# A change to a kernel

A Trainium2 kernel in raw Bass for eight cores. Each change is traced through the code before it is run; then its result is given, and at the end why.

## The inputs

From the reference program:

~~~python
kernel_name = 'mk_macaron_d1_jaxref_1024_b41fd2'
def setup_inputs(seed: int = 0):
    np.random.seed(seed)
    _w = jnp.asarray
    def _L0_attn_setup():
        import jax, jax.numpy as jnp
        import numpy as np
        D = 1024
        H = 16
        DH = D // H
        B, N = (4, 1024)
        key = jax.random.key(seed)
        k0, k1, k2 = jax.random.split(key, 3)
        x = jax.random.normal(k0, (B, N, D), jnp.float32)
        Wkqv = jax.random.normal(k1, (H, D, 2 * D + DH), jnp.float32) * 0.02
        bkqv = jnp.zeros((H, 2 * D + DH), jnp.float32)
        Wp = jax.random.normal(k2, (D, D), jnp.float32) * 0.02
        bp = jnp.zeros((D,), jnp.float32)
        return {'x': x, 'Wkqv': Wkqv, 'bkqv': bkqv, 'Wp': Wp, 'bp': bp}
    _L0_attn_in = _L0_attn_setup()
    def _L0_ffn_setup():
        import jax, jax.numpy as jnp
        import numpy as np
        DM = 1024
        NEXPERTS = 32
        EXPERTSETS = 4
        EXPERTSIZE = 32
        BATCH, SEQ = (4, 2048)
        key = jax.random.key(seed)
        k0, k1, k2, k3 = jax.random.split(key, 4)
        scale = 0.02
        x = jax.random.normal(k0, (BATCH, SEQ, DM), jnp.float32)
        controller = jax.random.normal(k1, (DM, NEXPERTS, EXPERTSETS), jnp.float32) * scale
        f1 = jax.random.normal(k2, (DM, NEXPERTS, EXPERTSETS, EXPERTSIZE), jnp.float32) * scale
        bias = jnp.zeros((NEXPERTS, EXPERTSETS, EXPERTSIZE), jnp.float32)
        f2 = jax.random.normal(k3, (NEXPERTS, EXPERTSETS, EXPERTSIZE, DM), jnp.float32) * scale
        return {'x': x, 'controller': controller, 'f1': f1, 'bias': bias, 'f2': f2}
    _L0_ffn_in = _L0_ffn_setup()
    _d = {
        "L0_attn_x": _L0_attn_in["x"],
        "L0_attn_Wkqv": _L0_attn_in["Wkqv"],
        "L0_attn_bkqv": _L0_attn_in["bkqv"],
        "L0_attn_Wp": _L0_attn_in["Wp"],
        "L0_attn_bp": _L0_attn_in["bp"],
        "L0_ffn_controller": _L0_ffn_in["controller"],
        "L0_ffn_f1": _L0_ffn_in["f1"],
        "L0_ffn_bias": _L0_ffn_in["bias"],
        "L0_ffn_f2": _L0_ffn_in["f2"],
    }
    _x0 = _d["L0_attn_x"]
    _d["L0_attn_x"] = jax.random.normal(jax.random.fold_in(jax.random.key(seed), 1), (8, 2048, 1024), dtype=_x0.dtype)
    del _x0
    return _d
~~~

## The kernel

This version passes the check below. Parts that the changes do not touch are left out, as marked.

~~~python
import contextlib
import numpy as np
import ml_dtypes
import concourse.bass as bass
import concourse.mybir as mybir
from concourse.bass_utils import run_bass_kernel_spmd
F32 = mybir.dt.float32
BF16 = mybir.dt.bfloat16
AF = mybir.ActivationFunctionType
ALU = mybir.AluOpType
AX = mybir.AxisListType.X
N_CORE = 8
T = 2048
D = 1024
H = 16
NESF = 4096
OF = 2112
NSTEP = 16 * H
ORDER = [3, 15, 0, 14, 1, 13, 2, 12, 4, 11, 5, 10, 6, 9, 7, 8]
def runs(first, n, longest):
    out = []
    for i in range(n):
        if out and (first + i) % 6 and out[-1][1] < longest:
            out[-1][1] += 1
        else:
            out.append([i, 1])
# ... lines 27 to 53 stand in the diff
    return 16 * (4 * (u // 32) + u % 16 // 4 + 1)
def stored(u):
    return 16 * (u // 4 - 3)
def _host_consts():
    bf = ml_dtypes.bfloat16
    p, t = np.arange(128)[:, None], np.arange(128)[None, :]
    ident = np.eye(128, dtype=bf)
# ... lines 61 to 63 left out
    gmask = (p // 32 == np.arange(4)[None, :]).astype(bf)
# ... lines 65 to 67 left out
def build_program():
# ... lines 69 to 75 left out
    bkqv = nc.dram_tensor("bkqv", [H, OF], F32, kind="ExternalInput").ap()
# ... lines 77 to 81 left out
    ctrl = nc.dram_tensor("ctrl", [D, 128], F32, kind="ExternalInput").ap()
# ... lines 83 to 98 left out
    with stk:
        def sem(name):
            return stk.enter_context(nc.semaphore(name))
        s_const = sem("s_const")
        s_ctl = sem("s_ctl")
        s_xa = [sem(f"s_xa{i}") for i in range(4)]
        s_xd = [sem(f"s_xd{i}") for i in range(4)]
        s_so = [sem(f"s_so{i}") for i in range(4)]
# ... lines 107 to 121 stand in the diff
        p_lg = sem("p_lg")
        p_pt = sem("p_pt")
# ... lines 124 to 128 left out
        p_m = sem("p_m")
# ... lines 130 to 135 stand in the diff
        v_pa = sem("v_pa")
        v_var = sem("v_var")
        v_nmi = sem("v_nmi")
        v_lg = sem("v_lg")
        v_bd = sem("v_bd")
# ... lines 141 to 148 left out
        v_m = sem("v_m")
        v_nat = sem("v_nat")
        v_wc = sem("v_wc")
# ... lines 152 to 157 stand in the diff
        a_di = sem("a_di")
        a_in = sem("a_in")
        a_f2 = sem("a_f2")
        a_inv2 = sem("a_inv2")
# ... lines 162 to 167 stand in the diff
        g_bp = sem("g_bp")
        def sb(st, name, shape, dt, **k):
            return st.enter_context(nc.sbuf_tensor(name, shape, dt, **k))
        ident = sb(stk, "ident", [128, 128], BF16)
# ... lines 172 to 174 left out
        gmask = sb(stk, "gmask", [128, 4], BF16)
        pmask = sb(stk, "pmask", [128, 128], BF16)
        spread = sb(stk, "spread", [128, 512], BF16)
        fb = sb(stk, "fb", [128, 32], F32)
# ... lines 179 to 186 stand in the diff
        def bank(b, w=512, off=0):
            return psF[:, 512 * b + off: 512 * b + off + w]
        def pbank(b):
            return bank(b) if b < 6 else psO[:, 512 * (b - 6): 512 * (b - 5)]
        p1 = contextlib.ExitStack()
# ... lines 192 to 201 left out
        lnb = sb(p1, "lnb", [128, 2048], BF16)
        bd = sb(p1, "bd", [128, 1024], BF16)
        ctrl_sb = sb(t1, "ctrl_sb", [128, 1024], F32)
# ... lines 205 to 215 left out
        ln2_fm = sb(rstk, "ln2_fm", [128, 16384], BF16, side="right")
        p2 = contextlib.ExitStack()
# ... lines 218 to 220 left out
        bq_row = sb(p2, "bq_row", [128, 1024], F32)
# ... lines 222 to 224 left out
        stg = sb(p2, "stg", [128, 2048], BF16)
        wv_sb = sb(p2, "wv_sb", [128, 8 * 130], BF16)
        c_sb = sb(p2, "c_sb", [128, H], F32)
        u_sb = sb(p2, "u_sb", [128, 16], F32)
        w_sb = sb(p2, "w_sb", [128, 16], F32)
        t_sb = sb(p2, "t_sb", [128, 32], F32)
        mxv = sb(p2, "mxv", [128, 16], F32)
# ... lines 232 to 238 stand in the diff
        P_sb = [sb(p2, f"P_sb{i}", [128, 2048 if i % 2 else 1024], BF16) for i in range(4)]
        PT_sb = [sb(p2, f"PT_sb{i}", [128, 2048 if i % 2 else 1024], BF16) for i in range(4)]
        bqT_sb = sb(p2, "bqT_sb", [128, 8 * H], F32)
        bkT_sb = sb(p2, "bkT_sb", [128, 8 * H], F32)
# ... lines 243 to 245 left out
        def slot(u):
            return xa[:, 1024 * (u % 4): 1024 * (u % 4 + 1)]
# ... lines 248 to 265 left out
        def f2_evacuated(f, r):
            m = 64 * f + r // 2 + 1
            return (v_f2 if r % 2 else a_f2), m
        def ffn_sync(e, f, src, dst):
            e.dma_start(ctrl_sb[:].rearrange("p (c n) -> p c n", c=8),
                        ctrl.rearrange("(c p) n -> p c n", p=128)).then_inc(s_ctl, 16)
            def load(n):
                u = xa_use(f, 0, n)
                if n >= 4:
                    e.wait_ge(p_t, 2 * (16 * f + n - 3))
                    e.wait_ge(g_ca, 16 * f + n - 3)
                e.dma_start(slot(u), block(src, n)).then_inc(s_xa[u % 4], 16)
            for n in range(4):
                load(n)
            if f == 1:
                for n in range(2):
                    e.wait_ge(v_pa, n + 1)
                    e.dma_start(block(xs2, n), slot(n)).then_inc(s_so[n], 16)
            for n in range(16):
                if f == 1 and n + 2 < 16:
                    e.wait_ge(v_pa, n + 3)
                    e.dma_start(block(xs2, n + 2), slot(n + 2)).then_inc(s_so[(n + 2) % 4], 16)
                if n + 4 < 16:
                    load(n + 4)
            if f == 0:
                e.wait_ge(p_lg, 4)
                e.dma_start(bp_row[:], bp_r[0, :].partition_broadcast(128)).then_inc(s_bp, 16)
# ... lines 293 to 303 stand in the diff
                e.dma_start(block(dst, n), slot(u)).then_inc(s_so[u % 4], 16)
        def sync_program(e):
            e.dma_start(ident32[:], c_ident32).then_inc(s_const, 16)
            e.dma_start(ident[:], c_ident).then_inc(s_const, 16)
            e.dma_start(tie[:], c_tie).then_inc(s_const, 16)
            e.dma_start(gmask[:], c_gmask).then_inc(s_const, 16)
            e.dma_start(pmask[:], c_pmask).then_inc(s_const, 16)
            e.dma_start(spread[:], c_spread).then_inc(s_const, 16)
            e.dma_start(fb[:], fbias_dc).then_inc(s_const, 16)
# ... lines 313 to 338 stand in the diff
                e.wait_ge(s_so[i], stored(60 + i))
        def ffn_pool(e, f):
# ... lines 341 to 344 left out
            def load_f2(i):
                s, dh = i // 2, i % 2
                if i >= 2:
                    e.wait_ge(p_f2, 128 * f + 16 * (i - 1))
                e.dma_start(f2_slot(i).rearrange("p (b d) -> p b d", b=8),
                            f2.rearrange("(s b p) d -> s p b d", s=4, b=8)[
                                s, :, :, 512 * dh: 512 * (dh + 1)]).then_inc(s_f2[i % 2], 16)
            if f == 0:
                e.memset(inner[:], 0.0).then_inc(g_z, 1)
            else:
                e.wait_ge(p_s, SCORES[NSTEP])
                e.dma_start(wp_sb[:].rearrange("p (c d) -> p c d", c=8),
# ... lines 357 to 376 stand in the diff
            e.wait_ge(p_t, 32 * (f + 1))
            e.wait_ge(g_ca, 16 * (f + 1))
# ... lines 379 to 410 left out
        def head_weights(e, h):
            e.wait_ge(p_cb, 8)
            if h > 0:
                e.wait_ge(p_m, 16 * h)
            e.dma_start(wq_sb[:].rearrange("p (c i) -> p c i", c=8),
                        wqT[h].rearrange("(c p) i -> p c i", p=128)).then_inc(s_wqk, 16)
            e.dma_start(wk_sb[:].rearrange("p (c i) -> p c i", c=8),
                        wkT[h].rearrange("(c p) i -> p c i", p=128)).then_inc(s_wqk, 16)
        def pool_program(e):
            ffn_pool(e, 0)
            e.wait_ge(p_cb, 32)
            nn = 0
            def natural(col, h):
                nonlocal nn
                for c in range(8):
                    if nn >= 4:
                        e.wait_ge(v_nat, nn - 3)
                    e.dma_start(nat[nn % 4][:], wkqv[h, 128 * c: 128 * (c + 1),
                                                     col: col + 1024]).then_inc(s_nat[nn % 4], 16)
                    nn += 1
            def value_weights(g):
                if g > 0:
                    e.wait_ge(p_v, 16 * g)
                e.dma_start(wv_sb[:].rearrange("p (c n) -> p c n", c=8)[:, :, 0:128],
                            wv.rearrange("(c p) n -> p c n", p=128)[
                                :, :, 128 * g: 128 * (g + 1)]).then_inc(s_wv, 16)
            def key_row(h):
                if h > 0:
                    e.wait_ge(v_nat, nn)
                e.dma_start(bk_row[:], bkqv[h, 0:1024].partition_broadcast(128)
                            ).then_inc(s_bk, 16)
            e.dma_start(bq_row[:], bkqv[0, 1024:2048].partition_broadcast(128)).then_inc(s_bq, 16)
            natural(0, 0)
            for h in range(2):
# ... lines 445 to 463 stand in the diff
                e.wait_ge(s_const, 128)
# ... lines 465 to 481 stand in the diff
                for hf in range(2):
# ... lines 483 to 490 left out
            def logits(t):
                m = 16 * f + 4 * t
                e.wait_ge(a_e, 2 * m + 8)
                if t == 0:
                    e.wait_ge(s_ctl, 16 * (f + 1))
                elif t > 0:
                    e.wait_ge(v_bd, m)
# ... lines 498 to 502 left out
            def choices(t):
# ... lines 504 to 507 left out
                i.then_inc(p_pt, 1)
            def dispatch(n):
                m = 16 * f + n
                banks = di_banks(f)
                e.wait_ge(g_ca, m + 1)
# ... lines 513 to 518 stand in the diff
                             xlb[:, 1024 * (n % 4) + 128 * c: 1024 * (n % 4) + 128 * (c + 1)],
                             bd[:, 512 * (n % 2): 512 * (n % 2 + 1)],
                             start=True, stop=True).then_inc(p_di, 1)
# ... lines 522 to 532 stand in the diff
                    dispatch(n - 4)
                if n < 16 and n % 4 == 3:
                    logits(n // 4)
            def first(s):
# ... lines 537 to 557 left out
            def second(s):
                e.wait_ge(a_in, 16 * f + 4 * s + 4)
                e.wait_ge(v_in, 16 * f + 4 * s + 4)
                for dh in range(2):
                    i2 = 2 * s + dh
# ... lines 563 to 580 left out
            for s in range(4):
                if s < 3:
                    first(s + 1)
                select(s)
                second(s)
# ... lines 586 to 591 stand in the diff
                for dh in range(2):
                    for s in range(4):
                        i = e.matmul(bank(2 * (n % 3) + dh),
# ... lines 595 to 612 stand in the diff
                    e.wait_ge(*ring_release(n - 6))
                return n % 6
# ... lines 615 to 621 stand in the diff
                    i = e.matmul(psO[:, 512 * (k % 2): 512 * (k % 2) + 64],
                                 PT_sb[k % 4][:, 128 * i2: 128 * (i2 + 1)],
# ... lines 624 to 630 stand in the diff
                             start=(c == 0), stop=(c == 7))
            i.then_inc(p_c, 1)
            e.wait_ge(v_c, 2)
            for h in range(H):
# ... lines 635 to 657 stand in the diff
                                         ln2_fm[:, 2048 * c + 512 * ts: 2048 * c + 512 * (ts + 1)],
                                         start=(c == 0), stop=(c == 7))
                        i.then_inc(p_q, 1)
                if h % 2 == 0:
# ... lines 662 to 668 stand in the diff
                                         wv_sb[:, 130 * c: 130 * (c + 1)],
                                         start=(c == 0), stop=(c == 7))
                        i.then_inc(p_v, 1)
                for p in range(16):
                    k = 16 * h + p
                    qb = ORDER[p]
                    if p == 0:
                        e.wait_ge(a_q, 32 * h + 8)
                    elif p == 1:
# ... lines 678 to 696 stand in the diff
            ffn_pe(e, 1)
# ... lines 698 to 711 left out
        def shift(e, n, done):
            q = n % 4
            e.scalar_tensor_tensor(stat[:, 20 + q: 21 + q], stat[:, 2 * q: 2 * q + 1], -1.0,
                                   stat[:, 16 + q: 17 + q], ALU.mult, ALU.mult).then_inc(done, 1)
        def ffn_dve(e, f):
            for n in range(-2, 20):
                m = 16 * f + n
                if n >= 4 and n % 4 == 0:
# ... lines 720 to 727 left out
                    e.tensor_tensor(permT[:, 512 * t: 512 * (t + 1)].rearrange(
# ... lines 729 to 734 stand in the diff
                    if f == 1:
                        e.wait_ge(p_pj, n + 3)
                        for dh in range(2):
                            xh = slot(u)[:, 512 * dh: 512 * (dh + 1)]
# ... lines 739 to 745 left out
                    moments(e, slot(u), n + 2, v_var)
                if 0 <= n + 1 < 16:
                    e.wait_ge(a_inv, m + 2)
# ... lines 749 to 763 stand in the diff
# ... lines 764 to 794 left out
            for n in range(16):
                u = xa_use(f, 1, n)
                e.wait_ge(s_xd[u % 4], landed(u))
                for dh in range(2):
                    xh = slot(u)[:, 512 * dh: 512 * (dh + 1)]
                    e.wait_ge(p_cb, 32 * f + 2 * n + dh + 1)
                    e.scalar_tensor_tensor(xh, bank(2 * (n % 3) + dh), 0.5, xh,
                                           ALU.mult, ALU.add).then_inc(v_cb, 1)
# ... lines 803 to 816 left out
        def inner_of(k, h, q):
# ... lines 818 to 821 left out
# ... lines 822 to 829 stand in the diff
# ... lines 830 to 832 left out
            e.scalar_tensor_tensor(bqT_sb[:], bqT_sb[:], 1.0 / 32.0, bkT_sb[:],
                                   ALU.mult, ALU.mult).then_inc(v_c, 1)
            nn = 0
            def natural(row, to, blocks=range(8)):
                nonlocal nn
                for c in blocks:
                    e.wait_ge(s_nat[nn % 4], 16 * (nn // 4 + 1))
                    e.scalar_tensor_tensor(nat[nn % 4][:], nat[nn % 4][:], 1.0 / 32.0, row[:],
                                           ALU.mult, ALU.mult,
                                           accum_out=to[:, c: c + 1]).then_inc(v_nat, 1)
                    nn += 1
            def query_bias(h, blocks=range(8)):
                e.wait_ge(s_bq, 16 * (h + 1))
                natural(bq_row, u_sb[:, 8 * (h % 2): 8 * (h % 2) + 8], blocks)
            def key_bias(h):
                e.wait_ge(s_bk, 16 * (h + 1))
                natural(bk_row, w_sb[:, 8 * (h % 2): 8 * (h % 2) + 8])
            def output(k):
# ... lines 851 to 857 stand in the diff
                e.wait_ge(v_own, w)
                w = vstep(e.reciprocal(lsum[:, 4 + k % 4: 5 + k % 4], lsum[:, k % 4: k % 4 + 1]))
                e.wait_ge(p_av, k + 1)
                e.wait_ge(v_own, w)
# ... lines 862 to 867 stand in the diff
                for ib in range(8):
                    for jh in range(2):
# ... lines 870 to 895 stand in the diff
                        e.tensor_tensor(V_sb[:, 128 * tb: 128 * (tb + 1)], bank(b, 128),
                                        bv_row[:, 64 * h: 64 * h + 128], ALU.add).then_inc(v_v, 1)
                    e.wait_ge(v_v, 16 * (h // 2 + 1))
                for p in range(16):
                    k = 16 * h + p
                    qb = ORDER[p]
                    nb = banks_of(qb)
                    kw = 128 * (qb + 1) - 512 * (nb - 1)
                    m0 = 8 * (k % 2)
# ... lines 905 to 915 stand in the diff
                    e.wait_ge(v_own, w)
                    w = vstep(e.reduce_max(mxv[:, m0 + nv: m0 + nv + 1], bank(b, kw), AX))
                    nv += 1
                    e.wait_ge(v_own, w)
                    w = vstep(e.reduce_max(nmx[:, k % 4: k % 4 + 1], mxv[:, m0: m0 + nv], AX,
                                           negate=True))
                    t = t_sb[:, 2 * qb + h % 2: 2 * qb + h % 2 + 1]
# ... lines 923 to 932 stand in the diff
# ... lines 933 to 948 left out
        def ffn_act(e, f):
            def copy(dst, src):
                return e.activation(dst, src, AF.Copy)
            for n in range(-2, 20):
# ... lines 953 to 962 left out
                if n >= 4:
                    for c in DI_A[f]:
                        dispatched(e, f, n - 4, c, copy).then_inc(a_di, 1)
# ... lines 966 to 979 left out
            for s in range(4):
                if s < 3:
                    inner_act(s + 1)
# ... lines 983 to 988 stand in the diff
                        e.wait_ge(v_var2, n + 1)
                        deviation(e, n, a_inv2)
# ... lines 991 to 1008 stand in the diff
                    k = 16 * h + p
# ... lines 1010 to 1026 stand in the diff
            attn_act(e)
            ffn_act(e, 1)
        blk = stk.enter_context(nc.Block())
# ... lines 1030 to 1035 left out
def kernel(L0_attn_x, L0_attn_Wkqv, L0_attn_bkqv, L0_attn_Wp, L0_attn_bp,
# ... lines 1037 to 1039 left out
    bkqv = np.asarray(L0_attn_bkqv, dtype=np.float32)
# ... lines 1041 to 1053 left out
    bkqv = np.ascontiguousarray(bkqv)
# ... lines 1055 to 1061 left out
    ident, ident32, mneg, tie, gmask, pmask, spread = _host_consts()
# ... lines 1063 to 1073 left out
~~~

## The check

Each version is built for the chip and then run in the instruction-level simulator with its race detector on. The run must end, and the outputs must be finite and agree with the reference within bounds. A version can fail by a data race, a semaphore race, a deadlock, NaN or inf, wrong values, a read of memory that it has not written, or a refusal by the build. The simulator fills memory that was never written with NaN and refuses most reads of bytes that still belong to an earlier tile.

## Change 1, to the kernel above

~~~diff
--- before.py
+++ after.py
@@ -27,27 +27,40 @@
     return out
 def banks_of(qb):
     return (qb + 4) // 4
-def ring_starts():
-    n, pieces = 0, 0
-    m0, q0, v0, s0, sc, ex = [], [], [], [], [], [0]
-    scores = 0
+def halves_of(k):
+    return 1 if ORDER[k % 16] < 8 else 2
+def ring_uses():
+    uses, first = [], {}
+    def add(kind, i, n):
+        first[kind, i] = len(uses)
+        uses.extend((kind, i, j) for j in range(n))
     for h in range(H):
-        m0.append(n)
-        n += 16
-        q0.append(n)
-        n += 32
-        v0.append(n)
-        n += 16 if h % 2 == 0 else 0
+        for ib in range(8):
+            add("M", 8 * h + ib, 2)
+            if h > 0 and ib < 2:
+                add("T", 16 * h - 2 + ib, halves_of(16 * h - 2 + ib))
+            if h > 0 and h % 2 == 0 and ib == 5:
+                add("A", h // 2 - 1, 2)
+        add("Q", h, 32)
+        if h % 2 == 0:
+            add("V", h // 2, 16)
         for p in range(16):
-            nb = banks_of(ORDER[p])
-            s0.append(n)
-            sc.append(scores)
-            scores += nb
-            pieces += len(runs(n, nb, 2))
-            ex.append(pieces)
-            n += nb
-    return m0, q0, v0, s0, sc + [scores], ex
-RM, RQ, RV, RS, SCORES, PIECES = ring_starts()
+            k = 16 * h + p
+            add("S", k, banks_of(ORDER[p]))
+            if p >= 2:
+                add("T", k - 2, halves_of(k - 2))
+    add("T", NSTEP - 2, halves_of(NSTEP - 2))
+    add("T", NSTEP - 1, halves_of(NSTEP - 1))
+    add("A", H // 2 - 1, 2)
+    return uses, first
+USES, FIRST = ring_uses()
+SCORES, PIECES, TURNED, TURNED_V = [0], [0], [0], [0]
+for _k in range(NSTEP):
+    _nb = banks_of(ORDER[_k % 16])
+    SCORES.append(SCORES[-1] + _nb)
+    PIECES.append(PIECES[-1] + len(runs(FIRST["S", _k], _nb, 2)))
+    TURNED.append(TURNED[-1] + halves_of(_k))
+    TURNED_V.append(TURNED_V[-1] + halves_of(_k) - 1)
 def xa_use(f, late, n):
     return 32 * f + 16 * late + n
 def landed(u):
@@ -107,15 +120,12 @@
         s_f1 = [sem(f"s_f1{i}") for i in range(4)]
         s_f2 = [sem(f"s_f2{i}") for i in range(2)]
         s_bp = sem("s_bp")
-        s_ln = [sem(f"s_ln{i}") for i in range(2)]
         s_wqk = sem("s_wqk")
         s_nat = [sem(f"s_nat{i}") for i in range(4)]
         s_bq = sem("s_bq")
         s_bk = sem("s_bk")
         s_wv = sem("s_wv")
         s_row = sem("s_row")
-        s_pt = [sem(f"s_pt{i}") for i in range(4)]
-        s_sa = sem("s_sa")
         s_wp = sem("s_wp")
         p_pj = sem("p_pj")
         p_t = sem("p_t")
@@ -130,6 +140,9 @@
         p_q = sem("p_q")
         p_v = sem("p_v")
         p_s = sem("p_s")
+        p_tp = sem("p_tp")
+        p_sa = sem("p_sa")
+        p_lt = sem("p_lt")
         p_av = sem("p_av")
         p_c = sem("p_c")
         v_own = sem("v_own")
@@ -152,6 +165,7 @@
         v_v = sem("v_v")
         v_nm = sem("v_nm")
         v_o = sem("v_o")
+        v_tp = sem("v_tp")
         a_own = sem("a_own")
         a_inv = sem("a_inv")
         a_e = sem("a_e")
@@ -162,6 +176,9 @@
         a_ap2 = sem("a_ap2")
         a_q = sem("a_q")
         a_ex = sem("a_ex")
+        a_tp = sem("a_tp")
+        a_sa = sem("a_sa")
+        a_lt = sem("a_lt")
         g_ap = sem("g_ap")
         g_ca = sem("g_ca")
         g_z = sem("g_z")
@@ -179,8 +196,10 @@
         bnst = sb(stk, "bnst", [128, 48], F32)
         stat = sb(stk, "stat", [128, 32], F32)
         gmax = sb(stk, "gmax", [128, 16], F32)
+        pst = contextlib.ExitStack()
+        psB = pst.enter_context(nc.psum_tensor("psB", [128, 6144], BF16))
+        pst.close()
         psF = stk.enter_context(nc.psum_tensor("psF", [128, 3072], F32))
-        pst = contextlib.ExitStack()
         psT = pst.enter_context(nc.psum_tensor("psT", [128, 2048], BF16))
         pst.close()
         psO = stk.enter_context(nc.psum_tensor("psO", [128, 1024], F32))
@@ -232,7 +251,7 @@
         nmx = sb(p2, "nmx", [128, 8], F32)
         smx = sb(p2, "smx", [128, 16], F32)
         lsum = sb(p2, "lsum", [128, 8], F32)
-        sb(p2, "fill1", [128, 180], F32)
+        sb(p2, "fill1", [128, 376], F32)
         Q_sb = sb(p2, "Q_sb", [128, 16384], BF16)
         sa = sb(p2, "sa", [128, 16384], BF16)
         M_sb = sb(p2, "M_sb", [128, 8192], BF16)
@@ -293,11 +312,6 @@
             for n in range(16):
                 u = xa_use(f, 1, n)
                 if f == 0:
-                    e.wait_ge(a_ap2, n + 1)
-                    e.dma_start_transpose(
-                        ln2_fm[:].rearrange("p (c t) -> p c t", c=8)[:, :, 128 * n: 128 * (n + 1)],
-                        lnb[:, 1024 * (n % 2): 1024 * (n % 2 + 1)].rearrange(
-                            "p (c k) -> p c k", c=8)).then_inc(s_ln[n % 2], 16)
                     e.wait_ge(g_bp, n + 1)
                 else:
                     e.wait_ge(v_cb, 32 * f + 2 * n + 2)
@@ -313,26 +327,10 @@
             e.dma_start(mneg[:], c_mneg).then_inc(s_const, 16)
             ffn_sync(e, 0, x_in, xs1)
             e.wait_ge(p_cb, 32)
-            for i in range(2):
-                e.wait_ge(s_ln[i], 16 * 8)
+            e.wait_ge(p_lt, 16)
             e.dma_start(bv_row[:], bv_r[0, :].partition_broadcast(128)).then_inc(s_row, 16)
             e.dma_start(bqT_sb[:], bqT).then_inc(s_row, 16)
             e.dma_start(bkT_sb[:], bkT).then_inc(s_row, 16)
-            for k in range(NSTEP):
-                n = ORDER[k % 16] + 1
-                e.wait_ge(a_ex, PIECES[k + 1])
-                if k >= 4:
-                    e.wait_ge(p_av, k - 3)
-                e.dma_start_transpose(
-                    PT_sb[k % 4][:, 0: 128 * n].rearrange("p (i q) -> p i q", i=n),
-                    P_sb[k % 4][:, 0: 128 * n].rearrange("p (i k) -> p i k", i=n)
-                ).then_inc(s_pt[k % 4], 16)
-                if k % 32 == 31:
-                    hp = k // 32
-                    e.wait_ge(v_o, k + 1)
-                    e.dma_start_transpose(
-                        sa[:].rearrange("p (i c q) -> p i c q", i=16, c=8)[:, :, hp, :],
-                        stg[:].rearrange("p (i k) -> p i k", i=16)).then_inc(s_sa, 16)
             e.wait_ge(p_q, 32 * H)
             ffn_sync(e, 1, xs1, out)
             for i in range(4):
@@ -357,20 +355,24 @@
                             wp.rearrange("(c p) d -> p c d", p=128)).then_inc(s_wp, 16)
             load_f1(0)
             load_f1(1)
-            for n in range(16):
-                m = 16 * f + n
+            def norm(n):
                 u = xa_use(f, 0, n)
-                e.wait_ge(v_nmi, m + 1)
+                e.wait_ge(v_nmi, 16 * f + n + 1)
                 if f == 1:
                     e.wait_ge(s_so[u % 4], stored(u))
                 e.tensor_scalar(slot(u), slot(u), stat[:, 16 + n % 4: 17 + n % 4],
                                 stat[:, 20 + n % 4: 21 + n % 4],
                                 op0=ALU.mult, op1=ALU.add).then_inc(g_ap, 1)
+            norm(0)
+            for n in range(16):
+                m = 16 * f + n
+                if n + 1 < 16:
+                    norm(n + 1)
                 e.wait_ge(g_ap, m + 1)
                 if n >= 4:
                     e.wait_ge(p_di, 8 * (m - 3))
                 e.tensor_copy(xlb[:, 1024 * (n % 4): 1024 * (n % 4 + 1)],
-                              slot(u)).then_inc(g_ca, 1)
+                              slot(xa_use(f, 0, n))).then_inc(g_ca, 1)
             if f == 1:
                 e.wait_ge(p_pj, 16)
                 e.memset(inner[:], 0.0).then_inc(g_z, 1)
@@ -445,19 +447,17 @@
                 key_row(h)
                 natural(1024, h)
             value_weights(0)
-            for h in range(H):
+            for h in range(1, H):
+                head_weights(e, h)
+                e.wait_ge(v_nat, nn)
+                e.dma_start(bq_row[:], bkqv[h, 1024:2048].partition_broadcast(128)
+                            ).then_inc(s_bq, 16)
+                natural(0, h)
+                if h % 2 == 0:
+                    value_weights(h // 2)
                 if h + 1 < H:
-                    e.wait_ge(v_nat, nn)
-                    e.dma_start(bq_row[:], bkqv[h + 1, 1024:2048].partition_broadcast(128)
-                                ).then_inc(s_bq, 16)
-                    natural(0, h + 1)
-                if h + 2 < H:
-                    key_row(h + 2)
-                    natural(1024, h + 2)
-                if h % 2 == 1 and h + 1 < H:
-                    value_weights((h + 1) // 2)
-                if h + 1 < H:
-                    head_weights(e, h + 1)
+                    key_row(h + 1)
+                    natural(1024, h + 1)
             ffn_pool(e, 1)
         def ffn_pe(e, f):
             if f == 0:
@@ -465,17 +465,18 @@
             else:
                 e.wait_ge(a_ex, PIECES[NSTEP])
                 e.wait_ge(v_o, NSTEP)
-                e.wait_ge(s_sa, 16 * 8)
+                e.wait_ge(a_sa, H)
                 e.wait_ge(s_wp, 16)
-            def project(n):
-                if n > 0:
+            def project(n, cs=range(8)):
+                if n > 0 and cs[0] == 0:
                     e.wait_ge(v_pa, n)
-                for dh in range(2):
-                    for c in range(8):
+                for c in cs:
+                    for dh in range(2):
                         i = e.matmul(bank(dh), sa[:, 1024 * n + 128 * c: 1024 * n + 128 * (c + 1)],
                                      wp_sb[:, 1024 * c + 512 * dh: 1024 * c + 512 * (dh + 1)],
                                      start=(c == 0), stop=(c == 7))
-                i.then_inc(p_pj, 1)
+                if cs[-1] == 7:
+                    i.then_inc(p_pj, 1)
             def tokens(n):
                 m = 16 * f + n
                 e.wait_ge(g_ap, m + 1)
@@ -513,6 +514,8 @@
                 e.wait_ge(v_bd, m + 1)
                 for c in range(8):
                     r = 8 * n + c
+                    if f == 1 and n + 7 < 16:
+                        project(n + 7, [c])
                     if r >= len(banks):
                         e.wait_ge(*di_evacuated(f, r - len(banks)))
                     e.matmul(pbank(banks[r % len(banks)]),
@@ -522,11 +525,12 @@
             if f == 1:
                 project(0)
                 project(1)
+                project(2)
             for n in range(20):
                 if n < 16:
                     tokens(n)
-                if f == 1 and n + 2 < 16:
-                    project(n + 2)
+                if f == 1 and n < 4:
+                    project(n + 3)
                 if n >= 4 and n % 4 == 0:
                     choices(n // 4 - 1)
                 if n >= 4:
@@ -586,6 +590,15 @@
             e.wait_ge(a_f2, 64 * (f + 1))
             e.wait_ge(v_f2, 64 * (f + 1))
             e.wait_ge(v_sel, 16 * (f + 1))
+            def turn_normed(n):
+                e.wait_ge(a_ap2, n + 1)
+                if n >= 2:
+                    e.wait_ge(a_lt, n - 1)
+                for c in range(8):
+                    i = e.transpose(psT[:, 1024 * (n % 2) + 128 * c: 1024 * (n % 2) + 128 * (c + 1)],
+                                    lnb[:, 1024 * (n % 2) + 128 * c: 1024 * (n % 2) + 128 * (c + 1)],
+                                    ident[:])
+                i.then_inc(p_lt, 1)
             for n in range(16):
                 if n >= 3:
                     e.wait_ge(v_cb, 32 * f + 2 * (n - 2))
@@ -595,18 +608,26 @@
                                      sel[:, 2048 * s + 128 * n: 2048 * s + 128 * (n + 1)],
                                      expert_out(s, n, dh), start=(s == 0), stop=(s == 3))
                     i.then_inc(p_cb, 1)
+                if f == 0 and n >= 2:
+                    turn_normed(n - 2)
+            if f == 0:
+                turn_normed(14)
+                turn_normed(15)
         def ring_release(n):
-            h = max(i for i in range(H) if RM[i] <= n)
-            if n < RQ[h]:
-                return v_m, 16 * h + n - RM[h] + 1
-            if n < RV[h]:
-                return a_q, 32 * h + n - RQ[h] + 1
-            if n < RS[16 * h]:
-                return v_v, 16 * (h // 2) + n - RV[h] + 1
-            k = max(i for i in range(16 * h, 16 * h + 16) if RS[i] <= n)
-            r = runs(RS[k], banks_of(ORDER[k % 16]), 2)
-            piece = max(i for i in range(len(r)) if r[i][0] <= n - RS[k])
-            return a_ex, PIECES[k] + piece + 1
+            kind, i, j = USES[n]
+            if kind == "M":
+                return v_m, 2 * i + j + 1
+            if kind == "Q":
+                return a_q, 32 * i + j + 1
+            if kind == "V":
+                return v_v, 16 * i + j + 1
+            if kind == "A":
+                return a_sa, 2 * i + j + 1
+            if kind == "T":
+                return (a_tp, i + 1) if j == 0 else (v_tp, TURNED_V[i + 1])
+            r = runs(FIRST["S", i], banks_of(ORDER[i % 16]), 2)
+            piece = max(x for x in range(len(r)) if r[x][0] <= j)
+            return a_ex, PIECES[i] + piece + 1
         def attn_pe(e):
             def take(n):
                 if n >= 6:
@@ -615,7 +636,9 @@
             def values(k):
                 n = ORDER[k % 16] + 1
                 c0 = 64 * ((k // 16) % 2)
-                e.wait_ge(s_pt[k % 4], 16 * (k // 4 + 1))
+                e.wait_ge(a_tp, k + 1)
+                if TURNED_V[k + 1]:
+                    e.wait_ge(v_tp, TURNED_V[k + 1])
                 if k >= 2:
                     e.wait_ge(v_o, k - 1)
                 for i2 in range(n):
@@ -624,7 +647,26 @@
                                  V_sb[:, 128 * i2 + c0: 128 * i2 + c0 + 64],
                                  start=(i2 == 0), stop=(i2 == n - 1))
                 i.then_inc(p_av, 1)
+            def turn(k):
+                n = ORDER[k % 16] + 1
+                e.wait_ge(a_ex, PIECES[k + 1])
+                for j in range(halves_of(k)):
+                    b = take(FIRST["T", k] + j)
+                    for i2 in range(8 * j, min(n, 8 * j + 8)):
+                        o = 1024 * b + 128 * (i2 - 8 * j)
+                        i = e.transpose(psB[:, o: o + 128],
+                                        P_sb[k % 4][:, 128 * i2: 128 * (i2 + 1)], ident[:])
+                    i.then_inc(p_tp, 1)
+            def turn_outputs(g):
+                e.wait_ge(v_o, 32 * (g + 1))
+                for j in range(2):
+                    b = take(FIRST["A", g] + j)
+                    for q in range(8):
+                        i = e.transpose(psB[:, 1024 * b + 128 * q: 1024 * b + 128 * (q + 1)],
+                                        stg[:, 128 * (8 * j + q): 128 * (8 * j + q + 1)], ident[:])
+                    i.then_inc(p_sa, 1)
             e.wait_ge(v_cb, 32)
+            e.wait_ge(a_lt, 16)
             e.wait_ge(v_c, 1)
             for c in range(8):
                 i = e.matmul(psO[:, 0:H], ones[:], bqT_sb[:, H * c: H * (c + 1)],
@@ -635,23 +677,24 @@
                 e.wait_ge(s_wqk, 32 * (h + 1))
                 for ib in range(8):
                     for jh in range(2):
-                        b = take(RM[h] + 2 * ib + jh)
+                        b = take(FIRST["M", 8 * h + ib] + jh)
                         for c in range(8):
                             i = e.matmul(bank(b),
                                          wq_sb[:, 1024 * c + 128 * ib: 1024 * c + 128 * (ib + 1)],
                                          wk_sb[:, 1024 * c + 512 * jh: 1024 * c + 512 * (jh + 1)],
                                          start=(c == 0), stop=(c == 7))
                         i.then_inc(p_m, 1)
+                    if h > 0 and ib < 2:
+                        turn(16 * h - 2 + ib)
                     if h > 0 and 1 <= ib <= 3:
                         values(16 * h - 4 + ib)
-                if h == 0:
-                    for i in range(2):
-                        e.wait_ge(s_ln[i], 16 * 8)
+                    if h > 0 and h % 2 == 0 and ib == 5:
+                        turn_outputs(h // 2 - 1)
                 for ts in range(4):
                     for jb in range(8):
                         if ts == 0:
                             e.wait_ge(v_m, 16 * h + (15 if jb < 4 else 16))
-                        b = take(RQ[h] + 8 * ts + jb)
+                        b = take(FIRST["Q", h] + 8 * ts + jb)
                         for c in range(8):
                             i = e.matmul(bank(b),
                                          M_sb[:, 1024 * c + 128 * jb: 1024 * c + 128 * (jb + 1)],
@@ -662,7 +705,7 @@
                     e.wait_ge(v_wc, h // 2 + 1)
                     e.wait_ge(s_wv, 16 * (h // 2 + 1))
                     for tb in range(16):
-                        b = take(RV[h] + tb)
+                        b = take(FIRST["V", h // 2] + tb)
                         for c in range(8):
                             i = e.matmul(bank(b, 130),
                                          ln2_fm[:, 2048 * c + 128 * tb: 2048 * c + 128 * (tb + 1)],
@@ -678,19 +721,25 @@
                         e.wait_ge(a_q, 32 * (h + 1))
                     for i2 in range(banks_of(qb)):
                         kw = min(512, 128 * (qb + 1) - 512 * i2)
-                        b = take(RS[k] + i2)
+                        b = take(FIRST["S", k] + i2)
                         for c in range(8):
                             i = e.matmul(bank(b, kw),
                                          Q_sb[:, 2048 * c + 128 * qb: 2048 * c + 128 * (qb + 1)],
                                          ln2_fm[:, 2048 * c + 512 * i2: 2048 * c + 512 * i2 + kw],
                                          start=(c == 0), stop=(c == 7))
                         i.then_inc(p_s, 1)
+                    if p >= 2:
+                        turn(k - 2)
                     if p >= 3:
                         if p == 3 and h % 2 == 0:
                             e.wait_ge(v_v, 16 * (h // 2 + 1))
                         values(k - 3)
-            for k in range(NSTEP - 3, NSTEP):
-                values(k)
+            turn(NSTEP - 2)
+            values(NSTEP - 3)
+            turn(NSTEP - 1)
+            values(NSTEP - 2)
+            values(NSTEP - 1)
+            turn_outputs(H // 2 - 1)
         def pe_program(e):
             ffn_pe(e, 0)
             attn_pe(e)
@@ -729,6 +778,17 @@
                         "p (g t) -> p g t", g=16), lg,
                         gmax[:].unsqueeze(2).to_broadcast([128, 16, 32]),
                         ALU.is_equal).then_inc(v_lg, 1)
+                if n >= 4:
+                    b = n - 4
+                    t = b // 4
+                    if b % 4 == 0:
+                        e.wait_ge(p_pt, 4 * f + t + 1)
+                    e.tensor_tensor(
+                        bd[:, 512 * (b % 2): 512 * (b % 2 + 1)].rearrange("p (s g) -> p s g", g=4),
+                        psT[:, 128 * (b % 4): 128 * (b % 4 + 1)].unsqueeze(2).to_broadcast(
+                            [128, 128, 4]),
+                        gmask[:].unsqueeze(1).to_broadcast([128, 128, 4]),
+                        ALU.mult).then_inc(v_bd, 1)
                 if n + 2 < 16:
                     u = xa_use(f, 0, n + 2)
                     e.wait_ge(s_xa[u % 4], landed(u))
@@ -749,15 +809,6 @@
                     shift(e, n + 1, v_nmi)
                 if n >= 4:
                     b = n - 4
-                    t = b // 4
-                    if b % 4 == 0:
-                        e.wait_ge(p_pt, 4 * f + t + 1)
-                    e.tensor_tensor(
-                        bd[:, 512 * (b % 2): 512 * (b % 2 + 1)].rearrange("p (s g) -> p s g", g=4),
-                        psT[:, 128 * (b % 4): 128 * (b % 4 + 1)].unsqueeze(2).to_broadcast(
-                            [128, 128, 4]),
-                        gmask[:].unsqueeze(1).to_broadcast([128, 128, 4]),
-                        ALU.mult).then_inc(v_bd, 1)
                     for c in DI_V[f]:
                         dispatched(e, f, b, c, e.tensor_copy).then_inc(v_di, 1)
             if f == 0:
@@ -822,8 +873,7 @@
             src = psF[ps, b: b + 256].rearrange("p (i e b g) -> p i e b g", i=4, e=4, b=4)
             return dst[:, :, :, 4 * h + q, :], src[:, :, q, :, :]
         def attn_dve(e):
-            for i in range(2):
-                e.wait_ge(s_ln[i], 16 * 8)
+            e.wait_ge(p_lt, 16)
             e.wait_ge(g_bp, 16)
             for i in range(4):
                 e.wait_ge(s_so[i], stored(28 + i))
@@ -851,7 +901,7 @@
                 qb, h = ORDER[k % 16], k // 16
                 np_ = PIECES[k + 1] - PIECES[k]
                 if k % 32 == 0 and k > 0:
-                    e.wait_ge(s_sa, 16 * (k // 32))
+                    e.wait_ge(p_sa, 2 * (k // 32))
                 e.wait_ge(a_ex, PIECES[k + 1])
                 w = vstep(e.reduce_sum(lsum[:, k % 4: k % 4 + 1],
                                        smx[:, 4 * (k % 4): 4 * (k % 4) + np_], AX))
@@ -862,6 +912,15 @@
                 e.tensor_scalar_mul(stg[:, 128 * qb + 64 * (h % 2): 128 * qb + 64 * (h % 2) + 64],
                                     psO[:, 512 * (k % 2): 512 * (k % 2) + 64],
                                     lsum[:, 4 + k % 4: 5 + k % 4]).then_inc(v_o, 1)
+            def turned(k):
+                n = ORDER[k % 16] + 1
+                if n > 8:
+                    e.wait_ge(p_tp, TURNED[k + 1])
+                    if k >= 4:
+                        e.wait_ge(p_av, k - 3)
+                    b = (FIRST["T", k] + 1) % 6
+                    e.tensor_copy(PT_sb[k % 4][:, 1024: 128 * n],
+                                  psB[:, 1024 * b: 1024 * b + 128 * (n - 8)]).then_inc(v_tp, 1)
             e.wait_ge(p_c, 1)
             e.tensor_copy(c_sb[:], psO[:, 0:H]).then_inc(v_c, 1)
             for h in range(H):
@@ -870,26 +929,25 @@
                         n = 2 * ib + jh
                         e.wait_ge(p_m, 16 * h + n + 1)
                         e.tensor_copy(M_sb[:, 1024 * ib + 512 * jh: 1024 * ib + 512 * (jh + 1)],
-                                      bank((RM[h] + n) % 6)).then_inc(v_m, 1)
+                                      bank((FIRST["M", 8 * h + ib] + jh) % 6)).then_inc(v_m, 1)
+                    if h > 0 and ib < 2:
+                        turned(16 * h - 2 + ib)
                     if h > 0 and 1 <= ib <= 3:
                         output(16 * h - 4 + ib)
-                    if h == 0:
-                        query_bias(0, [ib])
+                    query_bias(h, [ib])
                 if h == 0:
                     key_bias(0)
-                    key_bias(1)
+                if h % 2 == 1 and h + 1 < H:
+                    e.wait_ge(v_wc, h // 2 + 1)
+                if h + 1 < H:
+                    key_bias(h + 1)
                 if h % 2 == 0:
                     e.wait_ge(v_nat, nn)
                     e.tensor_copy(wv_sb[:].rearrange("p (c n) -> p n c", c=8)[:, 128:130, :],
                                   w_sb[:].rearrange("p (n c) -> p n c", n=2)).then_inc(v_wc, 1)
-                if h + 1 < H:
-                    query_bias(h + 1)
-                if h + 2 < H:
-                    e.wait_ge(v_wc, h // 2 + 1)
-                    key_bias(h + 2)
                 if h % 2 == 0:
                     for tb in range(16):
-                        b = (RV[h] + tb) % 6
+                        b = (FIRST["V", h // 2] + tb) % 6
                         e.wait_ge(p_v, 16 * (h // 2) + tb + 1)
                         e.tensor_tensor(t_sb[:, 2 * tb: 2 * tb + 2], bank(b, 2, 128),
                                         c_sb[:, h: h + 2], ALU.add)
@@ -905,11 +963,11 @@
                     nv = 0
                     if nb > 1:
                         e.wait_ge(p_s, SCORES[k] + nb - 1)
-                    for i0, n in runs(RS[k], nb - 1, 8):
-                        b = (RS[k] + i0) % 6
+                    for i0, n in runs(FIRST["S", k], nb - 1, 8):
+                        b = (FIRST["S", k] + i0) % 6
                         vstep(e.reduce_max(mxv[:, m0 + nv: m0 + nv + 1], bank(b, 512 * n), AX))
                         nv += 1
-                    b = (RS[k] + nb - 1) % 6
+                    b = (FIRST["S", k] + nb - 1) % 6
                     e.wait_ge(p_s, SCORES[k] + nb)
                     w = vstep(e.tensor_tensor(bank(b, 128, kw - 128), bank(b, 128, kw - 128),
                                               mneg[:], ALU.add))
@@ -923,10 +981,15 @@
                     e.wait_ge(v_own, w)
                     e.scalar_tensor_tensor(nmx[:, 4 + k % 4: 5 + k % 4], nmx[:, k % 4: k % 4 + 1],
                                            t, t, ALU.subtract, ALU.add).then_inc(v_nm, 1)
+                    if p >= 2:
+                        turned(k - 2)
                     if p >= 3:
                         output(k - 3)
-            for k in range(NSTEP - 3, NSTEP):
-                output(k)
+            turned(NSTEP - 2)
+            output(NSTEP - 3)
+            turned(NSTEP - 1)
+            output(NSTEP - 2)
+            output(NSTEP - 1)
         def dve_program(e):
             e.wait_ge(s_const, 128)
             ffn_dve(e, 0)
@@ -983,6 +1046,11 @@
                 for r in range(32 * s, 32 * s + 32, 2):
                     e.wait_ge(p_f2, 128 * f + r + 1)
                     copy(expert_out(s, r % 16, (r // 16) % 2), bank(r % 4)).then_inc(a_f2, 1)
+            def turned_normed(n):
+                e.wait_ge(p_lt, n + 1)
+                copy(ln2_fm[:].rearrange("p (c t) -> p c t", c=8)[:, :, 128 * n: 128 * (n + 1)],
+                     psT[:, 1024 * (n % 2): 1024 * (n % 2 + 1)].rearrange(
+                         "p (c t) -> p c t", c=8)).then_inc(a_lt, 1)
             if f == 0:
                 for n in range(17):
                     if n < 16:
@@ -991,18 +1059,42 @@
                     if n > 0:
                         e.wait_ge(v_nmi2, n)
                         if n > 2:
-                            e.wait_ge(s_ln[(n - 1) % 2], 16 * ((n - 1) // 2))
+                            e.wait_ge(p_lt, n - 2)
                         normed(e, lnb[:, 1024 * ((n - 1) % 2): 1024 * ((n - 1) % 2 + 1)],
                                slot(xa_use(f, 1, n - 1)), n - 1).then_inc(a_ap2, 1)
+                    if n > 1:
+                        turned_normed(n - 2)
+                turned_normed(15)
         def attn_act(e):
+            def turned(k):
+                n = min(8, ORDER[k % 16] + 1)
+                e.wait_ge(p_tp, TURNED[k] + 1)
+                if k >= 4:
+                    e.wait_ge(p_av, k - 3)
+                b = FIRST["T", k] % 6
+                e.activation(PT_sb[k % 4][:, 0: 128 * n], psB[:, 1024 * b: 1024 * b + 128 * n],
+                             AF.Copy).then_inc(a_tp, 1)
+            def turned_outputs(g):
+                for j in range(2):
+                    b = (FIRST["A", g] + j) % 6
+                    e.wait_ge(p_sa, 2 * g + j + 1)
+                    e.activation(
+                        sa[:].rearrange("p (i c q) -> p i c q", i=16, c=8)[:, 8 * j: 8 * j + 8, g, :],
+                        psB[:, 1024 * b: 1024 * (b + 1)].rearrange("p (i q) -> p i q", i=8),
+                        AF.Copy).then_inc(a_sa, 1)
             for h in range(H):
+                if h > 0:
+                    turned(16 * h - 2)
+                    turned(16 * h - 1)
+                    if h % 2 == 0:
+                        turned_outputs(h // 2 - 1)
                 e.wait_ge(v_nat, 8 if h == 0 else 16 * h + 16)
                 for n in range(32):
                     ts, jb = n // 8, n % 8
                     e.wait_ge(p_q, 32 * h + n + 1)
                     e.activation(
                         Q_sb[:, 2048 * jb + 512 * ts: 2048 * jb + 512 * (ts + 1)],
-                        bank((RQ[h] + n) % 6), AF.Identity,
+                        bank((FIRST["Q", h] + n) % 6), AF.Identity,
                         bias=u_sb[:, 8 * (h % 2) + jb: 8 * (h % 2) + jb + 1],
                         scale=1.0 / 32.0).then_inc(a_q, 1)
                 for p in range(16):
@@ -1010,17 +1102,22 @@
                     qb = ORDER[p]
                     W = 128 * (qb + 1)
                     nb = banks_of(qb)
+                    if p >= 2:
+                        turned(k - 2)
                     e.wait_ge(v_nm, k + 1)
                     if k >= 4:
-                        e.wait_ge(s_pt[k % 4], 16 * (k // 4))
-                    for x, (i0, n) in enumerate(runs(RS[k], nb, 2)):
+                        e.wait_ge(p_tp, TURNED[k - 3])
+                    for x, (i0, n) in enumerate(runs(FIRST["S", k], nb, 2)):
                         c0 = 512 * i0
                         c1 = min(W, 512 * (i0 + n))
                         e.activation(P_sb[k % 4][:, c0: c1],
-                                     bank((RS[k] + i0) % 6, c1 - c0), AF.Exp,
+                                     bank((FIRST["S", k] + i0) % 6, c1 - c0), AF.Exp,
                                      bias=nmx[:, 4 + k % 4: 5 + k % 4],
                                      accum_out=smx[:, 4 * (k % 4) + x: 4 * (k % 4) + x + 1]
                                      ).then_inc(a_ex, 1)
+            turned(NSTEP - 2)
+            turned(NSTEP - 1)
+            turned_outputs(H // 2 - 1)
         def act_program(e):
             e.wait_ge(s_const, 128)
             ffn_act(e, 0)
~~~

### Trace

1. The hunks in order:
   - `ring_uses` replaces `ring_starts`: one list of uses of the six psF banks, now with kinds "T" and "A".
   - Semaphores: `s_ln`, `s_pt`, `s_sa` go (7 in all); `p_tp, p_sa, p_lt, v_tp, a_tp, a_sa, a_lt` come (7).
   - `psB` aliases psF. `fill1` grows from 180 to 376 F32.
   - Sync loses its three DMA transposes; it and DVE wait `p_lt` 16.
   - Pool issues `norm(n+1)` before copy n. The weight loop of the heads is reordered.
   - PE: `project` by column list, `turn_normed`, `turn`, `turn_outputs`, a new `ring_release`.
   - DVE: `bd` moves up, `turned` is added, `query_bias`/`key_bias` are rescheduled.
   - ACT: `turned_normed`, `turned`, `turned_outputs`.

2. psB. 6144 bf16 is 12288 bytes, equal to psF's 3072 F32, opened and closed before psF, the same idiom as psT before psO. Bank b is `psB[:, 1024*b...]`, 2 KiB. Eight bf16 transposes of 128 columns fill one bank exactly with even runs at aligned starts. The Trainium skill's PSUM page states that a TensorE transpose writes its input dtype and that ScalarE and VectorE may read any dtype there, so the operands are legal.

3. Does PE take banks in list order? For h>0, ib=0: M, M, turn(16h-2); ib=1: M, M, turn(16h-1); ib=5, for even h: two A. Then 32 Q, 16 V for even h, then S(k) followed by T(k-2) from p=2. The tail is T(254), T(255), A(7). `attn_pe` calls in that very order; `values` takes no ring bank. Counts agree.

4. Are P_sb widths enough? ORDER's odd positions are 15,14,13,12,11,10,9,8, its even ones 3,0,1,2,4,5,6,7. Position 14 has qb 7: n=8, one half, 1024 columns, the width of an even P_sb. Position 15 has qb 8: n=9, and DVE copies columns 1024 to 1152 of a 2048-wide tile.

5. Can the score loop deadlock? PE order is S(k-1), T(k-3), S(k), T(k-2). ACT order is turned(k-3), exp(k-1), turned(k-2), exp(k). S(k) with four banks reaches back to uses n-6 to n-3, at latest S(k-1) or T(k-3), both released by ACT or DVE work before turned(k-2). T(k-2), with two halves from n', needs n'-6 and n'-5; S(k) holds at most n'-4 to n'-1, so T never needs exp(k). DVE's `v_nm` for k precedes its turned(k-2). No cycle.

6. WAR on P_sb and PT_sb. exp(k) waits `TURNED[k-3]`, which counts all halves through k-4. Both copies into PT wait `p_av` k-3, meaning values(k-4) finished. `values(k)` waits `a_tp` k+1 and `TURNED_V[k+1]`. Release of half 0 is a_tp, of half 1 v_tp, matching the engine that reads it.

7. Head outputs. For h=2, `turn_outputs(0)` at ib 5 waits v_o 32; DVE issues output(31) at ib 3. output(32) at p=3 waits p_sa 2, already behind PE. ACT's write `(i c q)` at c=g matches `sa[:, 1024*n + 128*c ...]` in project. a_sa ends at 16 = H, the wait in `ffn_pe`.

8. turn_normed. At combine n it turns n-2 and needs a_ap2 n-1, given in ACT iteration n-1, which needs combine results only through n-1 as far as the printed lines go; the DVE statistics there are left out. ACT's lnb overwrite waits p_lt n-2, so block n-3 is read. psT reuse waits a_lt n-1. Combining uses psF banks 0 to 5 only. attn_pe waits a_lt 16 before writing psO and before reading ln2_fm.

9. Weights. Pool order is q0, k0, k1, q1, k2, q2, k3. DVE consumes q0 (eight single blocks), k0, k1, q1, k2, q2, k3: the same. Query h is finished at v_nat 8 for h=0 and 16h+16 after (32, 48, 256), which is ACT's wait. w_sb slot 0 is overwritten at odd h after `v_wc` h//2+1; slot 1 at even h after the preceding odd head's wait. head_weights(h) waits p_m 16h, all of head h-1's M, which nothing later on Pool must enable.

10. Project inside dispatch. dispatch(n) at PE iteration n+4 runs project(n+7), whose c=0 waits v_pa n+7. That is DVE iteration n+4, block n+6, needing p_pj n+7, from project(n+6) one dispatch earlier. DVE's `bd` for n now precedes that step, and PE waits v_bd before the c loop, so is there a circle? DVE's bd at n%4==0 waits p_pt; choices precede dispatch on PE. No. Coverage: 0,1,2 first, 3 to 6 at n<4, 7 to 15 in dispatch 0 to 8. Last trip: project(15) waits v_pa 15, DVE iteration 12; DVE iteration 13 waits p_pj 16. Sound.

11. Does the earlier bd overwrite a buffer in use? bd(b) replaces bd(b-2). DVE's dispatched(b-1) in the previous iteration comes behind the reads of dispatch(b-2) on in-order PE; the body of `dispatched` is left out.

12. Pool: norm(n+1) before copy(n). norm(n+1) waits v_nmi n+2, DVE iteration n. That iteration needs the load of n+2, hence copy(n-2), already issued. At n%4==0 it also needs choices after tokens(n), which wait g_ap n+1, norm(n), earlier on Pool. copy(n) then waits p_di for dispatch(n-4): PE iteration n, after tokens(n). For f=1, store n+1 on sync follows load(n+2), held by copy(n-2). Each need lies earlier. Consecutive Pool instructions touch other slots, and copy(n) waits on norm(n)'s count.

13. fill1 adds 784 bytes and shifts Q_sb onwards; the placements and total cannot be formed from printed lines. First writers of the shifted tiles start behind p_lt 16 or later PE counts, as strong as the removed s_ln waits, which in turn followed a_ap2.

14. No printed line leaves a fault. The riskiest new access is the transpose into psB over a bank that held scores or Q; `take`, with `ring_release(n - 6)` naming the proper reader, closes it. The hidden SBUF layout after `fill1` keeps some doubt. The forecast is a pass.

Verdict before the run: it passes the check (chance of passing: 79 in 100).

### Result

The version failed with a data race.

~~~text
RaceCondition: Single-core race (core 0)
WRITE(PT_sb3) without proper synchronization with prior op WRITE(ctrl_sb) that updates s_ctl to 32, but this WRITE only waited on s_ctl >= 16. The prior op is SDMA packets on HWDGE queue of SP (qSPDynamicHW) engines 0,1,2,3,4,5,6,7,8,9,10,11,12,13,14,15 (#45 on engine 0).
Prior Instruction I-135 :  SP DMACopy out=[dt.float32@ctrl_sb_set:[[1024, 128], [128, 8], [1, 128]]] in=[dt.float32@ctrl_set:[[128, 128], [16384, 8], [1, 128]]] queue=qSPDynamicHW mode=Copy oob_is_err=True cce_op=AluOpType.bypass single_packet=False ant_dge_precooked=True  update:S[s_ctl]+=16
Current Instruction I-32718 : DVE TensorCopy out=[dt.bfloat16@PT_sb3_set+1024:[[2048, 128], [1, 896]]] in=[dt.bfloat16@psB_set:[[6144, 128], [1, 896]]]  update:S[v_tp]++1
~~~

## Trying a fix

The earlier write is SP's ctrl_sb load in ffn_sync(e, 1), which takes s_ctl to 32. The later one is DVE's PT_sb3 copy, 896 columns, so n is 15, p is 3. The two tiles evidently share bytes. SP used to walk all NSTEP transposes, waiting `a_ex`, `p_av` and finally v_o 256, before that load. The change deleted this loop, leaving `e.wait_ge(p_q, 32 * H)`. That count comes before the scores of head 15, so step 243 still fills PT_sb3. A repair can hold SP until attention has finished with its tiles. a_sa 16 does this: ACT waits p_sa 16, PE waits v_o 256 for it, after `values(255)`. Waiting v_o alone would leave PE's last reads of stg uncovered. Pool's own wait on `p_s` was not changed.

~~~diff
--- before.py
+++ after.py
@@ -332,5 +332,5 @@
             e.dma_start(bqT_sb[:], bqT).then_inc(s_row, 16)
             e.dma_start(bkT_sb[:], bkT).then_inc(s_row, 16)
-            e.wait_ge(p_q, 32 * H)
+            e.wait_ge(a_sa, H)
             ffn_sync(e, 1, xs1, out)
             for i in range(4):
~~~

ACT's last a_sa increment follows every write of PT_sb, and behind p_sa 16 lie all PE reads of PT_sb, P_sb and stg, so ctrl_sb and the slots are loaded only afterwards. p_q 512 is implied by PE order. Nothing leading to a_sa 16 needs SP's second phase, so no deadlock is added. The remaining risk is Pool's early wp_sb and f1 loads against the tiles shifted by fill1, whose placement is not printed. Chance of passing: 82 in 100.

The patched version passed the check.

The run confirms that the wait on a_sa 16 orders the second `ctrl_sb` load behind the PT_sb writes; the patched version was not run on a chip. The patch cures the fault. It holds the load, and the four slot loads after it, past `turn_outputs(7)`, later than PT_sb itself needs. Whether these tiles share bytes with stg rests on left-out lines. The passing run shows no other place to mend. The wider `fill1` was never tested alone.

## Why change 1 failed

The rule comes from the message: a DMA that refills bytes which another phase still uses must be ordered with that phase's last access. Before the change, the v_o wait in SP's own loop supplied this order, although it was written to guard the transpose of `stg`. A chip would be harmed (not run): SDMA and DVE write the same SBUF bytes, and PT data written after the load would corrupt the controller weights for the second FFN's logits.

The trace in hindsight. Step 1 noted that "Sync loses its three DMA transposes", but no step asked which waits went with the loop or what SP does next. Step 13 came nearest: "First writers of the shifted tiles start behind p_lt 16". It checked only entry into the attention phase and left out its exit, where the second FFN's buffers return over attention's.

Two printed facts showed the danger. The deleted block held `e.wait_ge(v_o, k + 1)`. The line left before `ffn_sync(e, 1, xs1, out)` was a wait on p_q, while the `turned` functions of ACT and DVE go on writing `PT_sb` after the Q matmuls of head 15. The separate stacks of `ctrl_sb` and `PT_sb` made sharing a question to settle even without exact addresses.

Step 6 closed `PT_sb` only against its own readers and writers, not against another tile on those bytes. Step 14's "No printed line leaves a fault" is therefore false. The counts in step 7, on which the patched version's wait on `a_sa` rests, hold.

To carry over. When a change deletes a block from one engine's stream, list the waits inside it and check which later instructions on that engine relied on them, above all a DMA into a tile of another phase that may share bytes with tiles still in use.
